# A change to a kernel

A Trainium2 kernel in raw Bass. Each change is traced through the code before it is run; then its result is given, and at the end why.

## The inputs

From the reference program:

~~~python
kernel_name = 'mk_gnn_preln_d2_gnn_r32_5f2463'
~~~

The reference program's inputs, by name, type and shape:

~~~text
x: float32 [3125, 128]
src: int32 [103125]
dst: int32 [103125]
edge_weight: float32 [103125]
L0_gnn_W_S_w: float32 [128, 128]
L0_gnn_W_S_b: float32 [128]
L0_gnn_W_N_w: float32 [128, 128]
L0_gnn_W_N_b: float32 [128]
L1_gnn_Wq: float32 [128, 128]
L1_gnn_bq: float32 [128]
L1_gnn_Wk: float32 [128, 128]
L1_gnn_bk: float32 [128]
L1_gnn_Wv: float32 [128, 128]
L1_gnn_bv: float32 [128]
L1_gnn_Ws: float32 [128, 128]
L1_gnn_bs: float32 [128]
~~~

## The kernel

This version passes the check below. Parts that the changes do not touch are left out, as marked.

~~~python
from contextlib import ExitStack
import numpy as np
import concourse.bass as bass
from concourse import mybir
ALU = mybir.AluOpType
ACT = mybir.ActivationFunctionType
AX = mybir.AxisListType.X
F32 = mybir.dt.float32
BF16 = mybir.dt.bfloat16
I32 = mybir.dt.int32
P = 128
N = 3125
D = 128
E = 103125
NT = -(-N // P)
NP = NT * P
EPS = 1e-5
CHUNK = 256
NCH = -(-E // CHUNK)
EP = NCH * CHUNK
EC = EP // P
# ... lines 22 to 36 stand in the diff
TWO = 2
BLOCKS = 4
HOTS = BLOCKS + 1
NG = QN // GP
FIELDS = 5
F_KEY, F_LO, F_W = 0, 1, 2
assert sum(n for _, n in WG) == NW
# ... lines 44 to 47 left out
PC = [(a, min(4, NT - a)) for a in range(0, NT, 4)]
NPC = len(PC)
SLOTS0 = 2 * NG
assert NPC < SLOTS0 and NPC % 2 == 1 and NT % 2 == 1
HC = 5
# ... lines 53 to 61 left out
assert sum(n for _, n in SG) == NT and NSG % 2 == 0 and LOOP_TO < NT
TG = [(a, min(4, NT - a)) for a in range(0, NT, 4)]
# ... lines 64 to 70 stand in the diff
        def sem(name):
# ... lines 72 to 78 stand in the diff
        def ps(i):
            return bank[i // 2][:, i % 2, :]
        xs = sb(outer, "xs", [P, NT, D])
        hT = sb(outer, "hT", [P, NP])
        hv = sb(outer, "hv", [P, NT, D])
        kT = sb(outer, "kT", [P, NP])
        qT = sb(outer, "qT", [P, NP])
        wts = sb(outer, "wts", [P, 6, D])
        bcol = sb(outer, "bcol", [P, 4])
        brow = sb(outer, "brow", [P, 3, D])
        ident = sb(outer, "ident", [P, P])
        ident_b = sb(outer, "ident_b", [P, P], BF16)
        ones = sb(outer, "ones", [P, P])
        mean = sb(outer, "mean", [P, NT])
        rstd = sb(outer, "rstd", [P, NT])
        flag = sb(outer, "flag", [1, 1], I32)
# ... lines 95 to 97 left out
        minus_b = sb(outer, "minus_b", [P, P], BF16)
        WS_, WN_, WQ_, WK_, WV_, WX_ = range(6)
        kt3 = kT[:].rearrange("p (t f) -> p t f", t=NT)
        hT3 = hT[:].rearrange("p (t f) -> p t f", t=NT)
        qt3 = qT[:].rearrange("p (t f) -> p t f", t=NT)
        stage_end = sem("stage_end")
        s_samp, s_dst, s_src, s_w, s_const, s_x, s_wts = (
            sem(n) for n in ("s_samp", "s_dst", "s_src", "s_w", "s_const", "s_x", "s_wts"))
        v_step = sem("v_step")
        s_ewx = sem("s_ewx")
        s_idx = sem("s_idx")
        s_chunk = [sem(f"s_chunk{g}") for g in range(len(WG))]
# ... lines 110 to 119 stand in the diff
        s_xin = sem("s_xin")
        s_xt = sem("s_xt")
        s_xtev = sem("s_xtev")
        s_init = sem("s_init")
        s_id = sem("s_id")
        s_tab = sem("s_tab")
        s_x0 = sem("s_x0")
        s_sum = sem("s_sum")
        s_std = sem("s_std")
        s_ln = sem("s_ln")
        s_xn = sem("s_xn")
        s_tp = sem("s_tp")
        s_hT = sem("s_hT")
        s_hn = sem("s_hn")
# ... lines 134 to 181 stand in the diff
        xn = sb(s2, "xn", [P, 2, HC, D])
        hc = sb(s2, "hc", [P, CW])
        stats = sb(s2, "stats", [P, HC, 6])
        mv = sb(s2, "mv", [P, HC, 2])
# ... lines 186 to 202 left out
        st = [sem("st0"), sem("st1")]
# ... lines 204 to 207 left out
        turned, l0_ev, l0_mm, l0_add, hvb_ready, acc_mm, acc_ev = (
            sem(n) for n in ("turned", "l0_ev", "l0_mm", "l0_add", "hvb_ready", "acc_mm", "acc_ev"))
# ... lines 210 to 238 left out
        def score_bank(g):
# ... lines 240 to 259 stand in the diff
            sp.dma_start(xs[0:N - full, NT - 1, :], x[full:N, :]).then_inc(s_x, 16)
            for i, w in enumerate((ws_t, wn_t, wq, wk, wv, wskip)):
                sp.dma_start(wts[:, i, :], w).then_inc(s_wts, 16)
            for i, b in enumerate((b_s, bq, bk)):
# ... lines 264 to 288 stand in the diff
                sp.dma_start(f_dnum[:], slow_iota).then_inc(fs_load, 16)
                fq = FD // P
                with sp.Fori(0, NF) as c:
                    with sp.Fori(0, NT) as h:
# ... lines 293 to 303 left out
            with sp.Else():
                def store_tile(i, v):
# ... lines 306 to 312 stand in the diff
                store_tile(NT // 2, 0)
                sp.wait_ge(st[0], 16 + 16 * (NT // 2 + 1))
                sp.wait_ge(st[1], 16 + 16 * (NT // 2))
            end_stage(sp, 2)
# ... lines 317 to 341 left out
        def _(pool):
# ... lines 343 to 351 stand in the diff
            for g, (a, n) in enumerate(WG):
                pool.wait_ge(s_idx, g + 1)
# ... lines 354 to 368 stand in the diff
                pool.wait_ge(ln_done, d + 1)
                if d >= 2:
                    pool.wait_ge(xn_turned, d - 1)
                inv, shift = (ln_c[:, d % 2, r, :].unsqueeze(2).to_broadcast([P, HC, D]) for r in range(2))
                pool.tensor_tensor(xn[:, d % 2, :, :], xs[:, d * HC:(d + 1) * HC, :], inv, ALU.mult).then_inc(xn_scaled, 1)
                pool.wait_ge(xn_scaled, d + 1)
                pool.tensor_tensor(xn[:, d % 2, :, :], xn[:, d % 2, :, :], shift, ALU.add).then_inc(xn_ready, 1)
# ... lines 376 to 402 left out
        @block.scalar
# ... lines 404 to 456 stand in the diff
            def act_piece(s, w, j):
                n = PC[j][1] * P
                at = (w + j) % 2
# ... lines 460 to 466 stand in the diff
                    with act.Fori(0, NT) as h:
                        act.wait_ge(fs_mm, c * NT + h + 1)
                        act.wait_ge(fs_free, c * NT + h + 1)
                        for a in range(2):
                            nc.scalar.activation(f_g[:, 0, a * FH:(a + 1) * FH], ps(a)[:, 0:FH], ACT.Ln,
                                                 bias=tiny_col[:, 0:1]).then_inc(fs_ev, 1)
# ... lines 473 to 481 left out
            with act.Else():
                def evacuate(t, v, uses, j):
                    u, g = j // NG, j % NG
                    if j == 0:
                        act.wait_ge(st[v], uses * 16 + 16)
                        act.wait_ge(turned, NPC * t + 1)
                    act.wait_ge(groups, 2 * NG + t * SLOTS0 + j + 1)
# ... lines 489 to 508 stand in the diff
                for j in range(NPC):
                    act_piece(NT - 1, 0, j)
            end_stage(act, 2)
            def root(d):
                act.wait_ge(ln_step, d * 3 + 3)
                nc.scalar.activation(ln_c[:, d % 2, 0, :], mv[:, :, 1], ACT.Sqrt, bias=eps_col[:, 0:1]).then_inc(ln_std, 1)
# ... lines 515 to 569 left out
        def _(dve):
            steps = [0]
            def step(ins):
                ins.then_inc(v_step, 1)
                steps[0] += 1
                dve.wait_ge(v_step, steps[0])
# ... lines 576 to 618 stand in the diff
                dve.wait_ge(v_step, steps[0])
# ... lines 620 to 654 stand in the diff
                dve.wait_ge(l0_mm, 2 + NPC * s + j + 1)
                dve.wait_ge(l0_add, NPC * s + j + 3)
                cols = slice(a * P, (a + n) * P)
                V.tensor_tensor(kT[:, cols], kT[:, cols], ps(6 + at)[:, 0:n * P], ALU.add).then_inc(l0_add, 1)
# ... lines 659 to 675 left out
            def inverse(d):
# ... lines 677 to 682 left out
                V.scalar_tensor_tensor(out=shift, in0=mv[:, :, 0], scalar=-1.0, in1=inv, op0=ALU.mult,
                                       op1=ALU.mult).then_inc(ln_done, 1)
            def dve_last_tile():
                for j in range(NPC):
                    dve_piece(NT - 1, 0, j)
# ... lines 688 to 693 stand in the diff
                V.tensor_copy(f_snum[:], f_dnum[:, 0:P]).then_inc(fs_cvt, 1)
                dve.wait_ge(fs_cvt, 3)
                dve.wait_ge(fs_exp, 1)
                def next_numbers(t, by):
                    V.tensor_scalar(t[:], t[:], float(by), None, ALU.add).then_inc(fs_num, 1)
# ... lines 699 to 718 left out
            with dve.Else():
                def quad(t, v, u, pieces, later):
                    q = t * 2 + u
                    dve.wait_ge(groups, (q + 1) * NG)
                    def along(f, n):
                        row = xt[:, f, bass.ds(q * QN, QN)].rearrange("p (m i) -> p m i", i=TWO)
                        return row.unsqueeze(2).to_broadcast([P, QN // TWO, n, TWO])
                    def table(tab, n):
                        return tab[:].unsqueeze(1).to_broadcast([P, QN // TWO, n, TWO])
                    def block(b):
                        return oh_key[:, u, :, b * KEYS:(b + 1) * KEYS, :]
                    V.tensor_tensor(block(0), along(F_KEY, KEYS), table(key_tab, KEYS), ALU.is_equal).then_inc(onehot, 1)
                    for j in pieces:
                        dve_piece(t - 2, v, j)
                    V.tensor_tensor(oh_lo[:, u, :, :, :], along(F_LO, P), table(lo_tab, P), ALU.is_equal).then_inc(onehot, 1)
                    dve.wait_ge(onehot, (t * 2 + u) * HOTS + 1)
                    for w in range(3):
                        V.tensor_tensor(block(1 + w), block(0), along(F_W + w, KEYS), ALU.mult).then_inc(onehot, 1)
                    for j in later:
                        dve_piece(t - 2, v, j)
# ... lines 739 to 747 stand in the diff
                dve_tile(NT - 1, 0, True)
                for j in range(NPC):
# ... lines 750 to 752 left out
            V.tensor_scalar(bcol[:, 3:4], bcol[:, 1:2], float(D) ** -0.5, None, ALU.mult).then_inc(s_qb, 1)
# ... lines 754 to 812 left out
                dve_step(t, t % RING, t // RING)
# ... lines 814 to 870 stand in the diff
                n = PC[j][1] * P
# ... lines 872 to 874 left out
                pe.wait_ge(l0_ev, 2 + NPC * s + j + 1)
                pe.wait_ge(l0_add, NPC + NPC * s + j + 1)
                T.matmul(ps(6 + at)[:, 0:n], hvb[:, w, :], wsb[:, at, 0:n], start=True, stop=True).then_inc(l0_mm, 1)
            def turn_sums(d):
                if d >= 1:
                    pe.wait_ge(ln_step, d * 3 - 2)
                for j in range(HC):
                    a = (d * HC + j) * P
                    ins = T.transpose(pair(0)[:, j * P:(j + 1) * P], kT[:, a:a + P], ident[:])
                ins.then_inc(r_turned, 1)
            def pe_last(j):
                if j == 4:
# ... lines 887 to 892 stand in the diff
                    if first:
                        pe.wait_ge(fs_ev, tiles_before * 4 + 4)
                    for k in range(2):
                        for a in range(2):
                            ins = T.matmul(ps(2 * k + a)[:, 0:FH], f_oh[:], f_od[:, k, a * FH:(a + 1) * FH], start=first,
# ... lines 898 to 918 left out
            with pe.Else():
# ... lines 920 to 936 left out
                def pe_turns(s, w, j):
                    if j == 0:
                        pe.wait_ge(evacs, 4 + (s + 1) * 2 * SLOTS0)
                    for piece in range(j, min(j + 2, NPC)):
                        pe_turn(s, w, piece, True)
                def pe_tile(t, v, before, two_before):
# ... lines 943 to 953 stand in the diff
                    pe_tile(i * 2, 0, True, True)
# ... lines 955 to 1043 left out
def _layout(a, pad, value):
    return np.concatenate([a, np.full((pad,) + a.shape[1:], value, a.dtype)])
def kernel(x, src, dst, edge_weight, L0_gnn_W_S_w, L0_gnn_W_S_b, L0_gnn_W_N_w, L0_gnn_W_N_b, L1_gnn_Wq, L1_gnn_bq,
           L1_gnn_Wk, L1_gnn_bk, L1_gnn_Wv, L1_gnn_bv, L1_gnn_Ws, L1_gnn_bs):
    import concourse.bacc as bacc
# ... lines 1049 to 1061 stand in the diff
        "edge_weight": _layout(np.asarray(edge_weight), EP - E, 0),
        "ids": ids.astype(np.float32),
        "consts": consts.astype(np.float32),
        "slow_iota": np.broadcast_to(np.arange(FD), (P, FD)).astype(np.float32),
# ... lines 1066 to 1078 left out
    build_gnn(nc, out=out, **args)
    res = run_bass_kernel_spmd(nc, [{f"in_{k}": v for k, v in arrays.items()}], core_ids=[0])
    return res.results[0]["out_0"]
~~~

## The check

Each version is built for the chip and then run in the instruction-level simulator with its race detector on. The run must end, and the outputs must be finite and agree with the reference within bounds. A version can fail by a data race, a semaphore race, a deadlock, NaN or inf, wrong values, a read of memory that it has not written, or a refusal by the build. The simulator fills memory that was never written with NaN and refuses most reads of bytes that still belong to an earlier tile.

## Change 1, to the kernel above

~~~diff
--- before.py
+++ after.py
@@ -22,15 +22,15 @@
 PAD_NODE = 1 << 20
 TAIL = P
 SLOTS = P
-WIN = SLOTS + 1
-REC = 8
-R_LO, R_HI, R_W = 2, 3, 4
+WORDS = 5
+W_KEY, W_LO, W_W = 0, 1, 2
 QN = 32
 NQ = NP // (2 * QN)
 NB = -(-NQ // 4)
 NW = NB
 WG = [(0, 2), (2, 3), (5, 3), (8, 3), (11, 2)]
-EARLY = 1
+LN_ACT = 17
+LN_DVE = NT - LN_ACT
 KEYS = 2 * NT
 GP = 8
 PW = 1024 // GP
@@ -64,7 +64,7 @@
 FD = 640
 NF = NP // FD
 FH = FD // 2
-def build_gnn(nc, x, dst, dst_next, dst_rows, samples, src, edge_weight, ids, consts, slow_iota,
+def build_gnn(nc, x, dst, dst_next, dst_far, dst_rows, samples, src, edge_weight, ids, consts, slow_iota,
               ws_t, wn_t, wq, wk, wv, wskip, b_s, b_n, bq, bk, bv, b_skip, out):
     outer = ExitStack()
     with outer:
@@ -72,7 +72,7 @@
             return outer.enter_context(nc.semaphore(name))
         def sb(stack, name, shape, dt=F32):
             return stack.enter_context(nc.sbuf_tensor(name, shape, dt))
-        records = nc.dram_tensor("records", (EP + TAIL, REC), BF16).ap()
+        records = nc.dram_tensor("records", (EP + TAIL, WORDS), F32).ap()
         gt = nc.dram_tensor("gt", (NT, P, NT, P), F32).ap()
         wt = nc.dram_tensor("wt", (NT, P, NT, P), F32).ap()
         bank = [outer.enter_context(nc.psum_tensor(f"bank{i}", [P, 2, 512], F32)) for i in range(4)]
@@ -110,10 +110,15 @@
         s_start = sem("s_start")
         s_win = [sem(f"s_win{g}") for g in range(len(WG))]
         s_split = sem("s_split")
+        s_part = sem("s_part")
+        s_far = sem("s_far")
+        s_hvb = sem("s_hvb")
+        s_badt = sem("s_badt")
+        s_lnd = sem("s_lnd")
+        slow_start = sem("slow_start")
         s_rec = sem("s_rec")
         s_recw = sem("s_recw")
         s_recst = sem("s_recst")
-        s_over = sem("s_over")
         s_bad = sem("s_bad")
         s_badsum = sem("s_badsum")
         s_flag = sem("s_flag")
@@ -134,48 +139,56 @@
         s_hnev = sem("s_hnev")
         def end_stage(eng, k):
             eng.drain().then_inc(stage_end, 1)
-            eng.wait_ge(stage_end, 5 * k)
+            eng.wait_ge(stage_end, 5 * (k - 1))
+        def start_slow(eng):
+            eng.drain().then_inc(slow_start, 1)
+            eng.wait_ge(slow_start, 5)
         s1 = ExitStack()
         win_stack = ExitStack()
         xt = sb(win_stack, "xt", [P, FIELDS, NB * P], BF16)
         lo_tab = sb(win_stack, "lo_tab", [P, P, TWO], BF16)
         key_tab = sb(win_stack, "key_tab", [P, KEYS, TWO], BF16)
         ctab = sb(s1, "ctab", [P, 2 * P + KEYS])
-        nid = sb(s1, "nid", [P, NW])
         samp_f = sb(s1, "samp_f", [P, NCH])
-        nmean = sb(s1, "nmean", [P, NT])
+        junk = sb(s1, "junk", [P, 6, NCH], BF16)
+        dst_i = sb(s1, "dst_i", [P, EC], I32)
+        dstn_i = sb(s1, "dstn_i", [P, EC], I32)
+        dstf_i = sb(s1, "dstf_i", [P, EC], I32)
+        odd_i = sb(s1, "odd_i", [P, EC], I32)
+        src_i = sb(s1, "src_i", [P, EC], I32)
+        w_in = sb(s1, "w_in", [P, EC])
+        src_lo = sb(s1, "src_lo", [P, EC], I32)
+        src_hi = sb(s1, "src_hi", [P, EC], I32)
+        part_b = sb(s1, "part_b", [P, 2, EC], BF16)
+        rest = sb(s1, "rest", [P, EC])
+        bad_e = sb(s1, "bad_e", [P, 2, EC])
+        rec = sb(s1, "rec", [P, EC, WORDS])
+        rpad = sb(s1, "rpad", [P, WORDS])
+        chunk = sb(s1, "chunk", [P, NW, CHUNK])
         cnt = sb(s1, "cnt", [P, NW])
         first = sb(s1, "first", [P, NW])
         first_i = sb(s1, "first_i", [P, NW], I32)
         cnt2 = sb(s1, "cnt2", [P, NW])
         start_f = sb(s1, "start_f", [P, NW])
+        bad = sb(s1, "bad", [P, 2])
+        nid = sb(s1, "nid", [P, 2, NW])
         start_i = sb(s1, "start_i", [P, NW], I32)
-        bad = sb(s1, "bad", [P, 2])
-        badsum = sb(s1, "badsum", [P, 1])
-        dst_i = sb(s1, "dst_i", [P, EC], I32)
-        dstn_i = sb(s1, "dstn_i", [P, EC], I32)
-        src_i = sb(s1, "src_i", [P, EC], I32)
-        w_in = sb(s1, "w_in", [P, EC])
-        src_lo = sb(s1, "src_lo", [P, EC], I32)
-        src_hi = sb(s1, "src_hi", [P, EC], I32)
-        t_f = sb(s1, "t_f", [P, EC])
-        rec = sb(s1, "rec", [P, EC, REC], BF16)
-        rec32 = rec[:].bitcast(F32)
-        rpad = sb(s1, "rpad", [P, REC // 2])
-        chunk = sb(s1, "chunk", [P, NW, CHUNK])
-        win = sb(s1, "win", [P, NW, WIN * REC], BF16)
-        win4 = win[:].rearrange("p k (e f) -> p k e f", f=REC)
-        win32 = win[:].bitcast(F32).rearrange("p k (e f) -> p k e f", f=REC // 2)
-        ahead = sb(s1, "ahead", [P, NW, SLOTS])
-        over = sb(s1, "over", [P, NW])
-        xin = sb(s1, "xin", [P, NB, FIELDS, SLOTS], BF16)
-        junk = xin[:].rearrange("p a b c -> p (a b c)")[:, 0:6 * NCH].rearrange("p (k c) -> p k c", k=6)
+        nmean = sb(s1, "nmean", [P, NT])
+        ln_st = sb(s1, "ln_st", [P, LN_DVE, 6])
+        ln_mv = sb(s1, "ln_mv", [P, LN_DVE, 2])
+        xin = sb(s1, "xin", [P, NW, SLOTS], BF16)
+        win = sb(s1, "win", [P, NW, SLOTS * WORDS])
+        win4 = win[:].bitcast(BF16).rearrange("p k (e f) -> p k e f", f=2 * WORDS)
+        win32 = win[:].rearrange("p k (e f) -> p k e f", f=WORDS)
         s1.close()
         s2 = ExitStack()
         oh_lo = sb(s2, "oh_lo", [P, 2, QN // TWO, P, TWO], BF16)
         oh_key = sb(s2, "oh_key", [P, 2, QN // TWO, BLOCKS * KEYS, TWO], BF16)
-        gst = sb(s2, "gst", [P, 2, NT, P])
-        wst = sb(s2, "wst", [P, 2, P * NT])
+        gst0 = sb(s2, "gst0", [P, NT, P])
+        wst0 = sb(s2, "wst0", [P, P * NT])
+        gst1 = sb(s2, "gst1", [P, NT, P])
+        wst1 = sb(s2, "wst1", [P, P * NT])
+        gst, wst = (gst0, gst1), (wst0, wst1)
         wsb = sb(s2, "wsb", [P, 2, 4 * P])
         hvb = sb(s2, "hvb", [P, 2, D])
         past_gl = sb(s2, "past_gl", [P, (P + KEYS) * (QN - TWO)], BF16)
@@ -240,20 +253,19 @@
             return bank[g % 2][:].rearrange("p a b -> p (a b)")
         def live(t):
             return not isinstance(t, int) or 0 <= t < NT
-        def xin_field(f):
-            return xin[:, :, f, :]
-        def win_field(cell):
-            return win4[:, :, 0:SLOTS, cell]
+        def window_field(b, f):
+            return xin[:, b, :] if f == F_KEY else win4[:, b, :, 2 * (W_LO + f - F_LO) + 1]
         def pair(i):
             return bank[i][:].rearrange("p a b -> p (a b)")
         @block.sync
         def _(sp):
             sp.dma_start(ctab[:], consts).then_inc(s_const, 16)
             sp.dma_start(nid[:], ids).then_inc(s_const, 16)
-            sp.dma_start(dst_i[:], dst.rearrange("(p c) -> p c", p=P)).then_inc(s_dst, 16)
-            sp.dma_start(dstn_i[:], dst_next.rearrange("(p c) -> p c", p=P)).then_inc(s_dst, 16)
             sp.dma_start(src_i[:], src.rearrange("(p c) -> p c", p=P)).then_inc(s_src, 16)
             sp.dma_start(w_in[:], edge_weight.rearrange("(p c) -> p c", p=P)).then_inc(s_w, 16)
+            sp.dma_start(dst_i[:], dst.rearrange("(p c) -> p c", p=P)).then_inc(s_dst, 16)
+            sp.dma_start(dstn_i[:], dst_next.rearrange("(p c) -> p c", p=P)).then_inc(s_far, 16)
+            sp.dma_start(dstf_i[:], dst_far.rearrange("(p c) -> p c", p=P)).then_inc(s_far, 16)
             sp.wait_ge(s_x0, 1)
             full = (NT - 1) * P
             sp.dma_start(xs[:, 0:NT - 1, :], x[0:full, :].rearrange("(t p) f -> p t f", p=P)).then_inc(s_x, 16)
@@ -264,25 +276,24 @@
                 sp.dma_start(bcol[:, i:i + 1], b.rearrange("(p a) -> p a", a=1)).then_inc(s_wts, 16)
             for i, b in enumerate((b_n, bv, b_skip)):
                 sp.dma_start(brow[:, i, :], b.rearrange("(a f) -> a f", a=1).to_broadcast([P, D])).then_inc(s_wts, 16)
-            sp.wait_ge(s_rec, 3)
-            sp.wait_ge(s_recw, 1)
-            sp.dma_start(records[0:EP, :].rearrange("(p c) f -> p c f", p=P), rec[:]).then_inc(s_recst, 16)
-            sp.dma_start(records[EP:EP + TAIL, :], rpad[:].bitcast(BF16)).then_inc(s_recst, 16)
-            sp.wait_ge(s_recst, 32)
             for s, n in ((groups, 2 * NG), (evacs, 4), (st[0], 16), (st[1], 16), (turned, NPC + 1), (l0_ev, 2),
                          (l0_mm, 2), (l0_add, NPC + 2), (masked, 2), (num_ready, RING), (mbc_ready, 1), (sub_done, 2 * NSG),
                          (pre_ready, 2), (out_ready, 2), (out_st[0], 16), (out_st[1], 16),
                          (fs_used, 1), (fs_ev, 4), (fs_free, 1)):
                 sp.sem_inc(s, n)
+            sp.wait_ge(s_rec, 3)
+            sp.wait_ge(s_recw, 2)
+            sp.dma_start(records[0:EP, :].rearrange("(p c) f -> p c f", p=P), rec[:]).then_inc(s_recst, 16)
+            sp.dma_start(records[EP:EP + TAIL, :], rpad[:]).then_inc(s_recst, 16)
             sp.wait_ge(s_flag, 1)
             slow = sp.value_load(flag[0:1, 0:1], min_val=0, max_val=1)
-            end_stage(sp, 1)
             def load_w(t, v):
                 tile = sp.snap(t) if not isinstance(t, int) else t
                 sp.wait_ge(turned, NPC * t + 1)
-                sp.dma_start(wst[:, v, :],
+                sp.dma_start(wst[v][:],
                              wt[bass.ds(tile, 1), :, :, :].rearrange("b p h n -> (b p) (h n)")).then_inc(fs_wl[v], 16)
             with sp.If(slow):
+                start_slow(sp)
                 sp.dma_start(f_i[:, 0, :], dst.rearrange("(p c) -> p c", p=P)).then_inc(fs_load, 16)
                 sp.dma_start(f_i[:, 1, :], src.rearrange("(p c) -> p c", p=P)).then_inc(fs_load, 16)
                 sp.dma_start(f_w[:], edge_weight.rearrange("(p c) -> p c", p=P)).then_inc(fs_load, 16)
@@ -306,7 +317,7 @@
                     tile = sp.snap(i * 2 + v)
                     sp.wait_ge(evacs, 4 + (i * 2 + v + 1) * (4 * NG))
                     sp.dma_start(gt[bass.ds(tile, 1), :, :, :].rearrange("b p h n -> (b p) (h n)"),
-                                 gst[:, v, :, :].rearrange("p h n -> p (h n)")).then_inc(st[v], 16)
+                                 gst[v][:].rearrange("p h n -> p (h n)")).then_inc(st[v], 16)
                 with sp.Fori(0, NT // 2) as i:
                     store_tile(i, 0)
                     store_tile(i, 1)
@@ -343,9 +354,8 @@
             pool.dma_start(samp_f[:], samples.to_broadcast([P, NCH])).then_inc(s_samp, 16)
             pool.memset(xs[:, NT - 1, :], 0.0).then_inc(s_x0, 1)
             pool.memset(ones[:], 1.0).then_inc(s_init, 1)
-            pool.memset(rpad[:, 0:1], float(PAD_NODE)).then_inc(s_init, 1)
-            pool.memset(rpad[:, 1:REC // 2], 0.0).then_inc(s_init, 1)
-            pool.memset(rec32[:, :, 3], 0.0).then_inc(s_init, 1)
+            pool.memset(rpad[:, 0:1], float(PAD_NODE * NT)).then_inc(s_init, 1)
+            pool.memset(rpad[:, 1:WORDS], 0.0).then_inc(s_init, 1)
             pool.memset(eps_col[:], EPS).then_inc(s_init, 1)
             pool.memset(tiny_col[:], TINY).then_inc(s_init, 1)
             pool.memset(steep_col[:], -STEEP).then_inc(s_init, 1)
@@ -354,15 +364,25 @@
                 for k in range(a, a + n):
                     pool.indirect_dma_start(chunk[:, k, :], None, dst_rows,
                                             bass.IndirectOffsetOnAxis(first_i[:, k:k + 1], 0)).then_inc(s_chunk[g], 16)
-            pool.wait_ge(s_recst, 32)
-            for g, (a, n) in enumerate(WG):
-                pool.wait_ge(s_start, g + 1)
-                for k in range(a, a + n):
-                    pool.indirect_dma_start(win[:, k, :], None, records,
-                                            bass.IndirectOffsetOnAxis(start_i[:, k:k + 1], 0)).then_inc(s_win[g], 16)
             pool.wait_ge(s_flag, 1)
             slow = pool.value_load(flag[0:1, 0:1], min_val=0, max_val=1)
-            end_stage(pool, 1)
+            def neighbour_features():
+                pool.wait_ge(s_wts, 16 * 12)
+                for n, (a, k) in enumerate(TG):
+                    pool.wait_ge(s_hnev, n + 1)
+                    pool.tensor_tensor(hv[:, a:a + k, :], hv[:, a:a + k, :], brow[:, 0:1, :].to_broadcast([P, k, D]),
+                                       ALU.add).then_inc(s_hvb, 1)
+            with pool.If(slow):
+                neighbour_features()
+                start_slow(pool)
+            with pool.Else():
+                pool.wait_ge(s_recst, 32)
+                for g, (a, n) in enumerate(WG):
+                    pool.wait_ge(s_start, g + 1)
+                    for k in range(a, a + n):
+                        pool.indirect_dma_start(win[:, k, :], None, records,
+                                                bass.IndirectOffsetOnAxis(start_i[:, k:k + 1], 0)).then_inc(s_win[g], 16)
+                neighbour_features()
             end_stage(pool, 2)
             pool.memset(vals[:, :, D:D + 1], 1.0)
             for d in range(NC):
@@ -404,53 +424,63 @@
         def _(act):
             act.wait_ge(s_w, 16)
             nc.scalar.activation(w_in[:], w_in[:], ACT.Exp, scale=-1.0).then_inc(s_ewx, 1)
-            act.wait_ge(s_init, 7)
-            act.wait_ge(s_dst, 32)
-            nc.scalar.copy(rec32[:, :, 0], dst_i[:]).then_inc(s_rec, 1)
-            act.wait_ge(s_split, 2)
-            nc.scalar.copy(rec[:, :, R_LO], src_lo[:]).then_inc(s_rec, 1)
-            nc.scalar.activation(rec[:, :, R_HI], src_hi[:], ACT.Identity, bias=1.0).then_inc(s_rec, 1)
-            act.wait_ge(s_init, 7)
+            act.wait_ge(s_split, 1)
+            nc.scalar.copy(rec[:, :, W_LO], src_lo[:]).then_inc(s_rec, 1)
+            for k in range(2):
+                act.wait_ge(s_part, 2 * k + 1)
+                nc.scalar.copy(rec[:, :, W_W + k], part_b[:, k, :]).then_inc(s_rec, 1)
+            act.wait_ge(s_const, 32)
+            nc.scalar.copy(lo_tab[:], ctab[:, 0:P].unsqueeze(2).to_broadcast([P, P, TWO])).then_inc(s_tab, 1)
+            nc.scalar.copy(key_tab[:], ctab[:, 2 * P:2 * P + KEYS].unsqueeze(2).to_broadcast([P, KEYS, TWO])).then_inc(s_tab, 1)
+            act.wait_ge(s_init, 6)
             act.wait_ge(s_x, 32)
-            for t in range(NT):
+            for t in range(LN_ACT):
                 nc.scalar.activation(kt3[:, t, :], xs[:, t, :], ACT.Identity, accum_out=nmean[:, t:t + 1]).then_inc(s_sum, 1)
+            for k in range(2):
+                act.wait_ge(s_badt, k + 1)
+                nc.scalar.activation(bad_e[:, k, :], bad_e[:, k, :], ACT.Identity, accum_out=bad[:, k:k + 1]).then_inc(s_bad, 1)
             act.wait_ge(s_ln, 1)
-            for t in range(NT):
+            for t in range(LN_ACT):
                 nc.scalar.activation(qt3[:, t, :], xs[:, t, :], ACT.Square, bias=nmean[:, t:t + 1],
                                      accum_out=rstd[:, t:t + 1]).then_inc(s_sum, 1)
-            act.wait_ge(s_sum, 2 * NT)
+            act.wait_ge(s_sum, 2 * LN_ACT)
+            act.wait_ge(s_lnd, 2)
             nc.scalar.activation(rstd[:], rstd[:], ACT.Sqrt, bias=eps_col[:, 0:1], scale=1.0 / D).then_inc(s_std, 1)
-            act.wait_ge(s_ln, 3)
-            for n, (a, k) in enumerate(TG):
+            act.wait_ge(s_flag, 1)
+            slow = act.value_load(flag[0:1, 0:1], min_val=0, max_val=1)
+            def normalise(n):
+                a, k = TG[n]
                 for t in range(a, a + k):
                     ins = nc.scalar.activation(kt3[:, t, :], xs[:, t, :], ACT.Relu, bias=nmean[:, t:t + 1],
                                                scale=mean[:, t:t + 1])
                 ins.then_inc(s_xn, 1)
-            def copy_turned():
-                for n, (a, k) in enumerate(TG):
-                    act.wait_ge(s_tp, n + 1)
-                    nc.scalar.copy(hT[:, a * P:(a + k) * P], ps(n % 2)[:, 0:k * P]).then_inc(s_hT, 1)
-            copy_turned()
-            act.wait_ge(s_const, 32)
-            nc.scalar.copy(lo_tab[:], ctab[:, 0:P].unsqueeze(2).to_broadcast([P, P, TWO])).then_inc(s_tab, 1)
-            nc.scalar.copy(key_tab[:], ctab[:, 2 * P:2 * P + KEYS].unsqueeze(2).to_broadcast([P, KEYS, TWO])).then_inc(s_tab, 1)
-            def take_windows(groups_):
-                for a, n in groups_:
-                    for b in range(a, a + n):
-                        act.wait_ge(s_xt, b + 1)
-                        nc.scalar.copy(xt[:, :, b * P:(b + 1) * P],
-                                       ps(4 + b % 2).bitcast(BF16)[:, 0:FIELDS * P].rearrange("p (f n) -> p f n", f=FIELDS)
-                                       ).then_inc(s_xtev, 1)
-            take_windows(WG[:EARLY])
-            act.wait_ge(s_wts, 16 * 12)
-            for j, (a, k) in enumerate(PC):
-                act.wait_ge(acc_mm, j + 1)
-                nc.scalar.activation(kT[:, a * P:(a + k) * P], ps(6 + j % 2)[:, 0:k * P], ACT.Identity,
-                                     bias=bcol[:, 0:1]).then_inc(acc_ev, 1)
-            take_windows(WG[EARLY:])
-            act.wait_ge(s_flag, 1)
-            slow = act.value_load(flag[0:1, 0:1], min_val=0, max_val=1)
-            end_stage(act, 1)
+            def copy_turned(n):
+                a, k = TG[n]
+                act.wait_ge(s_tp, n + 1)
+                nc.scalar.copy(hT[:, a * P:(a + k) * P], ps(n % 2)[:, 0:k * P]).then_inc(s_hT, 1)
+            def act_features(from_, to):
+                for n in range(from_, to):
+                    if n < len(TG):
+                        normalise(n)
+                    if n >= 1:
+                        copy_turned(n - 1)
+            def act_neighbours(from_, to):
+                for n in range(from_, to):
+                    a, k = TG[n]
+                    act.wait_ge(s_hn, n + 1)
+                    nc.scalar.copy(hv[:, a:a + k, :].rearrange("p t f -> p (t f)"), ps(6 + n % 2)[:, 0:k * D]).then_inc(s_hnev, 1)
+            def act_self(from_, to):
+                for j in range(from_, to):
+                    a, k = PC[j]
+                    act.wait_ge(acc_mm, j + 1)
+                    nc.scalar.activation(kT[:, a * P:(a + k) * P], ps(6 + j % 2)[:, 0:k * P], ACT.Identity,
+                                         bias=bcol[:, 0:1]).then_inc(acc_ev, 1)
+            def take_windows(from_, to):
+                for b in range(WG[from_][0], sum(WG[to - 1])):
+                    act.wait_ge(s_xt, b + 1)
+                    nc.scalar.copy(xt[:, :, b * P:(b + 1) * P],
+                                   ps(4 + b % 2).bitcast(BF16)[:, 0:FIELDS * P].rearrange("p (f n) -> p f n", f=FIELDS)
+                                   ).then_inc(s_xtev, 1)
             def act_hv(s, w):
                 act.wait_ge(l0_mm, NPC * s + 1)
                 nc.scalar.copy(hvb[:, w, :], hv[:, bass.ds(s, 1), :].rearrange("p t f -> p (t f)")).then_inc(hvb_ready, 1)
@@ -460,7 +490,13 @@
                 act.wait_ge(turned, NPC + 1 + NPC * s + j + 1)
                 act.wait_ge(l0_mm, NPC * s + j + 1)
                 nc.scalar.copy(wsb[:, at, 0:n], ps(4 + at)[:, 0:n]).then_inc(l0_ev, 1)
+            act.wait_ge(s_ln, 3)
+            act.wait_ge(s_wts, 16 * 12)
             with act.If(slow):
+                act_features(0, len(TG) + 1)
+                act_neighbours(0, len(TG))
+                act_self(0, NPC)
+                start_slow(act)
                 act.wait_ge(fs_load, 64)
                 nc.scalar.activation(f_w[:], f_w[:], ACT.Exp, scale=-1.0).then_inc(fs_exp, 1)
                 with act.Fori(0, NF) as c:
@@ -489,20 +525,35 @@
                     cells = pair(g % 2).rearrange("p (j c) -> p j c", c=PW)
                     node = u * 2 * QN + g * 2 * GP
                     counts = cells[:, :, 0:KEYS].rearrange("p j (s h) -> p h j s", s=2)
-                    place = gst[:, v, :, node:node + 2 * GP].rearrange("p h (j s) -> p h j s", s=2)
+                    place = gst[v][:, :, node:node + 2 * GP].rearrange("p h (j s) -> p h j s", s=2)
                     nc.scalar.activation(place, counts, ACT.Ln, bias=tiny_col[:, 0:1]).then_inc(evacs, 1)
-                    sums = wst[:, v, node * NT:(node + 2 * GP) * NT].rearrange("p (j c) -> p j c", c=KEYS)
+                    sums = wst[v][:, node * NT:(node + 2 * GP) * NT].rearrange("p (j c) -> p j c", c=KEYS)
                     nc.scalar.copy(sums, cells[:, :, KEYS:2 * KEYS]).then_inc(evacs, 1)
                 def act_tile(t, v, uses, before):
                     for j in range(SLOTS0):
                         evacuate(t, v, uses, j)
+                        if isinstance(t, int) and t == 0 and j == 3:
+                            act_neighbours(4, len(TG))
+                            take_windows(1, 3)
+                        if isinstance(t, int) and t == 0 and j == 7:
+                            act_self(0, 4)
+                            take_windows(3, 5)
+                        if isinstance(t, int) and t == 1 and j == 1:
+                            act_self(4, NPC)
+                            act.wait_ge(s_hvb, len(TG))
                         if before and j == 1:
                             act_hv(t - 1, 1 - v)
                         if before and j % 2 == 1:
                             for piece in range(j - 1, min(j + 1, NPC)):
                                 act_piece(t - 1, 1 - v, piece)
+                act_features(0, 3)
+                take_windows(0, 1)
+                act_features(3, len(TG) + 1)
+                act_neighbours(0, 4)
                 act_tile(0, 0, 0, False)
-                with act.Fori(0, NT // 2) as i:
+                act_tile(1, 1, 0, True)
+                act_tile(2, 0, 1, True)
+                with act.Fori(1, NT // 2) as i:
                     act_tile(i * 2 + 1, 1, i, True)
                     act_tile(i * 2 + 2, 0, i + 1, True)
                 act_hv(NT - 1, 0)
@@ -576,43 +627,21 @@
             V = nc.vector
             dve.wait_ge(s_samp, 16)
             dve.wait_ge(s_const, 32)
-            for g, (a, n) in enumerate(WG):
-                if g == 1:
-                    dve.wait_ge(s_src, 16)
-                    V.tensor_scalar(src_lo[:], src_i[:], P - 1, None, ALU.bitwise_and).then_inc(s_split, 1)
-                    V.tensor_scalar(src_hi[:], src_i[:], 7, None, ALU.arith_shift_right).then_inc(s_split, 1)
+            def look_up(g):
+                a, n = WG[g]
                 for k in range(a, a + n):
-                    last = V.tensor_scalar(junk[:, k - a, 0:NCH], samp_f[:], nid[:, k:k + 1], 0.0, ALU.is_lt, ALU.add,
+                    last = V.tensor_scalar(junk[:, k - a, 0:NCH], samp_f[:], nid[:, 0, k:k + 1], 0.0, ALU.is_lt, ALU.add,
                                            accum_out=cnt[:, k:k + 1])
                     steps[0] += 1
                     last.then_inc(v_step, 1)
                 dve.wait_ge(v_step, steps[0])
                 step(V.tensor_scalar(first[:, a:a + n], cnt[:, a:a + n], -1.0, 0.0, ALU.add, ALU.max))
                 V.tensor_copy(first_i[:, a:a + n], first[:, a:a + n]).then_inc(s_idx, 1)
-            dve.wait_ge(s_init, 7)
-            dve.wait_ge(s_ewx, 1)
-            step(V.tensor_copy(rec[:, :, R_W], w_in[:]))
-            step(V.tensor_tensor(t_f[:], w_in[:], rec[:, :, R_W], ALU.subtract))
-            step(V.tensor_copy(rec[:, :, R_W + 1], t_f[:]))
-            step(V.tensor_tensor(t_f[:], t_f[:], rec[:, :, R_W + 1], ALU.subtract))
-            V.tensor_copy(rec[:, :, R_W + 2], t_f[:]).then_inc(s_recw, 1)
-            dve.wait_ge(s_sum, NT)
-            V.tensor_scalar(nmean[:], nmean[:], -1.0 / D, None, ALU.mult).then_inc(s_ln, 1)
-            V.tensor_copy(ident[:], ctab[:, P:2 * P]).then_inc(s_id, 1)
-            V.tensor_copy(ident_b[:], ctab[:, P:2 * P]).then_inc(s_id, 1)
-            V.tensor_scalar(minus_b[:], ctab[:, P:2 * P], -1.0, None, ALU.mult).then_inc(s_id, 1)
-            for g, (a, n) in enumerate(WG):
-                if g == 1:
-                    dve.wait_ge(s_dst, 32)
-                    step(V.tensor_tensor(t_f[:], dstn_i[:], dst_i[:], ALU.is_lt))
-                    step(V.tensor_reduce(bad[:, 0:1], t_f[:], AX, ALU.add))
-                    dve.wait_ge(s_std, 1)
-                    V.reciprocal(mean[:], rstd[:]).then_inc(s_ln, 1)
-                    dve.wait_ge(s_ln, 2)
-                    V.tensor_tensor(nmean[:], nmean[:], mean[:], ALU.mult).then_inc(s_ln, 1)
+            def count_chunks(g):
+                a, n = WG[g]
                 dve.wait_ge(s_chunk[g], 16 * n)
                 for k in range(a, a + n):
-                    last = V.tensor_scalar(junk[:, k - a, 0:CHUNK], chunk[:, k, :], nid[:, k:k + 1], 0.0, ALU.is_lt,
+                    last = V.tensor_scalar(junk[:, k - a, 0:CHUNK], chunk[:, k, :], nid[:, 0, k:k + 1], 0.0, ALU.is_lt,
                                            ALU.add, accum_out=cnt2[:, k:k + 1])
                     steps[0] += 1
                     last.then_inc(v_step, 1)
@@ -620,35 +649,64 @@
                 step(V.scalar_tensor_tensor(out=start_f[:, a:a + n], in0=first[:, a:a + n], scalar=float(CHUNK),
                                             in1=cnt2[:, a:a + n], op0=ALU.mult, op1=ALU.add))
                 V.tensor_copy(start_i[:, a:a + n], start_f[:, a:a + n]).then_inc(s_start, 1)
+            look_up(0)
+            dve.wait_ge(s_src, 16)
+            V.tensor_scalar(src_lo[:], src_i[:], P - 1, None, ALU.bitwise_and).then_inc(s_split, 1)
+            V.tensor_scalar(src_hi[:], src_i[:], 7, None, ALU.arith_shift_right).then_inc(s_split, 1)
+            look_up(1)
+            dve.wait_ge(s_ewx, 1)
+            V.tensor_copy(part_b[:, 0, :], w_in[:]).then_inc(s_part, 1)
+            dve.wait_ge(s_part, 1)
+            V.tensor_tensor(rest[:], w_in[:], part_b[:, 0, :], ALU.subtract).then_inc(s_part, 1)
+            look_up(2)
+            dve.wait_ge(s_part, 2)
+            V.tensor_copy(part_b[:, 1, :], rest[:]).then_inc(s_part, 1)
+            dve.wait_ge(s_part, 3)
+            V.tensor_tensor(rec[:, :, W_W + 2], rest[:], part_b[:, 1, :], ALU.subtract).then_inc(s_recw, 1)
+            dve.wait_ge(s_dst, 16)
+            dve.wait_ge(s_split, 2)
+            V.scalar_tensor_tensor(out=rec[:, :, W_KEY], in0=dst_i[:], scalar=float(NT), in1=src_hi[:], op0=ALU.mult,
+                                   op1=ALU.add).then_inc(s_recw, 1)
+            look_up(3)
+            step(V.tensor_scalar(odd_i[:], dst_i[:], 1, None, ALU.bitwise_or))
+            dve.wait_ge(s_far, 32)
+            V.tensor_tensor(bad_e[:, 0, :], dstn_i[:], dst_i[:], ALU.is_lt).then_inc(s_badt, 1)
+            V.tensor_tensor(bad_e[:, 1, :], dstf_i[:], odd_i[:], ALU.is_le).then_inc(s_badt, 1)
+            look_up(4)
+            V.tensor_copy(ident[:], ctab[:, P:2 * P]).then_inc(s_id, 1)
+            V.tensor_copy(ident_b[:], ctab[:, P:2 * P]).then_inc(s_id, 1)
+            V.tensor_scalar(minus_b[:], ctab[:, P:2 * P], -1.0, None, ALU.mult).then_inc(s_id, 1)
+            dve.wait_ge(s_sum, LN_ACT)
+            V.tensor_scalar(nmean[:, 0:LN_ACT], nmean[:, 0:LN_ACT], -1.0 / D, None, ALU.mult).then_inc(s_ln, 1)
+            count_chunks(0)
+            dve.wait_ge(s_badsum, 1)
+            V.tensor_scalar(flag[:], ps(6)[0:1, 0:1], 1.0, None, ALU.min).then_inc(s_flag, 1)
+            dve.wait_ge(s_x, 32)
+            for t in range(LN_DVE):
+                last = V.bn_stats(ln_st[:, t, :], xs[:, LN_ACT + t, :])
+            step(last)
+            for t in range(LN_DVE):
+                last = V.bn_aggr(ln_mv[:, t, :], ln_st[:, t, :])
+            step(last)
+            V.tensor_scalar(nmean[:, LN_ACT:], ln_mv[:, :, 0], -1.0, None, ALU.mult).then_inc(s_lnd, 1)
+            V.tensor_scalar(rstd[:, LN_ACT:], ln_mv[:, :, 1], float(D), None, ALU.mult).then_inc(s_lnd, 1)
+            count_chunks(1)
+            count_chunks(2)
+            dve.wait_ge(s_std, 1)
+            V.reciprocal(mean[:], rstd[:]).then_inc(s_ln, 1)
+            dve.wait_ge(s_ln, 2)
+            dve.wait_ge(s_lnd, 1)
+            V.tensor_tensor(nmean[:], nmean[:], mean[:], ALU.mult).then_inc(s_ln, 1)
+            count_chunks(3)
+            count_chunks(4)
             def open_windows(g):
                 a, n = WG[g]
                 dve.wait_ge(s_win[g], 16 * n)
                 blocks = slice(a, a + n)
-                step(V.tensor_tensor(ahead[:, blocks, :], win32[:, blocks, 0:SLOTS, 0],
-                                     nid[:, blocks].unsqueeze(2).to_broadcast([P, n, SLOTS]), ALU.subtract))
-                V.scalar_tensor_tensor(out=over[:, blocks], in0=win32[:, blocks, SLOTS, 0], scalar=-1.0, in1=nid[:, blocks],
-                                       op0=ALU.add, op1=ALU.is_le).then_inc(s_over, 1)
-                V.scalar_tensor_tensor(out=xin_field(F_KEY)[:, blocks], in0=ahead[:, blocks, :], scalar=float(NT),
-                                       in1=win_field(R_HI)[:, blocks], op0=ALU.mult, op1=ALU.add).then_inc(s_xin, 1)
-                for f, cell in ((F_LO, R_LO), (F_W, R_W), (F_W + 1, R_W + 1), (F_W + 2, R_W + 2)):
-                    V.tensor_copy(xin_field(f)[:, blocks], win_field(cell)[:, blocks]).then_inc(s_xin, 1)
-            for g in range(EARLY):
-                open_windows(g)
-            dve.wait_ge(s_wts, 16 * 12)
-            for n, (a, k) in enumerate(TG):
-                dve.wait_ge(s_hn, n + 1)
-                V.tensor_tensor(hv[:, a:a + k, 0:D], ps(2 + n % 2)[:, 0:k * D].rearrange("p (t f) -> p t f", f=D),
-                                brow[:, 0:1, :].to_broadcast([P, k, D]), ALU.add).then_inc(s_hnev, 1)
-            for g in range(EARLY, len(WG)):
-                open_windows(g)
-            dve.wait_ge(s_over, len(WG))
-            step(V.tensor_reduce(bad[:, 1:2], over[:], AX, ALU.add))
-            V.tensor_reduce(badsum[:], bad[:], AX, ALU.add).then_inc(s_bad, 1)
-            dve.wait_ge(s_badsum, 1)
-            V.tensor_scalar(flag[:], ps(6)[0:1, 0:1], 1.0, None, ALU.min).then_inc(s_flag, 1)
+                V.tensor_tensor(xin[:, blocks, :], win32[:, blocks, :, W_KEY],
+                                nid[:, 1, blocks].unsqueeze(2).to_broadcast([P, n, SLOTS]), ALU.subtract).then_inc(s_xin, 1)
             dve.wait_ge(s_flag, 1)
             slow = dve.value_load(flag[0:1, 0:1], min_val=0, max_val=1)
-            end_stage(dve, 1)
             def dve_piece(s, w, j):
                 a, n = PC[j]
                 at = (w + j) % 2
@@ -688,6 +746,7 @@
                     if j == 2:
                         statistics(0)
             with dve.If(slow):
+                start_slow(dve)
                 dve.wait_ge(fs_load, 64)
                 V.tensor_copy(f_dst[:], f_i[:, 0, :]).then_inc(fs_cvt, 1)
                 V.tensor_copy(f_src[:], f_i[:, 1, :]).then_inc(fs_cvt, 1)
@@ -739,9 +798,18 @@
                 def dve_tile(t, v, two_before):
                     quad(t, v, 0, [0, 1] if two_before else [], [2, 3] if two_before else [])
                     quad(t, v, 1, [4, 5] if two_before else [], [6] if two_before else [])
+                open_windows(0)
                 dve.wait_ge(s_tab, 2)
-                dve_tile(0, 0, False)
+                dve.wait_ge(s_xtev, 1)
+                quad(0, 0, 0, [], [])
+                open_windows(1)
+                open_windows(2)
+                quad(0, 0, 1, [], [])
+                open_windows(3)
+                open_windows(4)
                 dve_tile(1, 1, False)
+                dve.wait_ge(s_xtev, NB)
+                dve.wait_ge(acc_ev, NPC)
                 with dve.Fori(1, NT // 2) as i:
                     dve_tile(i * 2, 0, True)
                     dve_tile(i * 2 + 1, 1, True)
@@ -814,57 +882,61 @@
         @block.tensor
         def _(pe):
             T = nc.tensor
-            pe.wait_ge(s_id, 3)
-            for n, (a, k) in enumerate(TG):
-                pe.wait_ge(s_xn, n + 1)
-                if n >= 2:
-                    pe.wait_ge(s_hT, n - 1)
-                for j in range(k):
-                    ins = T.transpose(ps(n % 2)[:, j * P:(j + 1) * P], kt3[:, a + j, :], ident[:])
-                ins.then_inc(s_tp, 1)
-            def turn_windows(g):
-                a, n = WG[g]
-                pe.wait_ge(s_xin, (g + 1) * FIELDS)
-                for b in range(a, a + n):
-                    if b >= 2:
-                        pe.wait_ge(s_xtev, b - 1)
-                    for f in range(FIELDS):
-                        ins = T.transpose(ps(4 + b % 2).bitcast(BF16)[:, f * P:(f + 1) * P], xin[:, b, f, :], ident_b[:])
-                    ins.then_inc(s_xt, 1)
-            for g in range(EARLY):
-                turn_windows(g)
-            pe.wait_ge(s_wts, 16 * 12)
-            for n, (a, k) in enumerate(TG):
-                pe.wait_ge(s_hT, n + 1)
-                if n >= 2:
-                    pe.wait_ge(s_hnev, n - 1)
-                for j in range(k):
-                    ins = T.matmul(ps(2 + n % 2)[:, j * D:(j + 1) * D], hT[:, (a + j) * P:(a + j + 1) * P], wts[:, WN_, :],
-                                   start=True, stop=True)
-                ins.then_inc(s_hn, 1)
-            for j, (a, k) in enumerate(PC):
-                if j >= 2:
-                    pe.wait_ge(acc_ev, j - 1)
-                T.matmul(ps(6 + j % 2)[:, 0:k * P], wts[:, WS_, :], hT[:, a * P:(a + k) * P], start=True,
-                         stop=True).then_inc(acc_mm, 1)
-            for g in range(EARLY, len(WG)):
-                turn_windows(g)
-            pe.wait_ge(s_bad, 1)
-            pe.wait_ge(acc_ev, NPC)
-            pe.wait_ge(s_init, 7)
-            T.matmul(ps(6)[0:1, 0:1], badsum[:], ones[:, 0:1], start=True, stop=True).then_inc(s_badsum, 1)
+            pe.wait_ge(s_bad, 2)
+            pe.wait_ge(s_init, 6)
+            for k in range(2):
+                ins = T.matmul(ps(6)[0:1, 0:1], bad[:, k:k + 1], ones[:, 0:1], start=k == 0, stop=k == 1)
+            ins.then_inc(s_badsum, 1)
             pe.wait_ge(s_flag, 1)
             slow = pe.value_load(flag[0:1, 0:1], min_val=0, max_val=1)
-            end_stage(pe, 1)
+            pe.wait_ge(s_id, 3)
+            def turn_features(from_, to):
+                for n in range(from_, to):
+                    a, k = TG[n]
+                    pe.wait_ge(s_xn, n + 1)
+                    if n >= 2:
+                        pe.wait_ge(s_hT, n - 1)
+                    for j in range(k):
+                        ins = T.transpose(ps(n % 2)[:, j * P:(j + 1) * P], kt3[:, a + j, :], ident[:])
+                    ins.then_inc(s_tp, 1)
+            def turn_windows(from_, to):
+                for g in range(from_, to):
+                    a, n = WG[g]
+                    pe.wait_ge(s_xin, g + 1)
+                    for b in range(a, a + n):
+                        if b >= 2:
+                            pe.wait_ge(s_xtev, b - 1)
+                        for f in range(FIELDS):
+                            ins = T.transpose(ps(4 + b % 2).bitcast(BF16)[:, f * P:(f + 1) * P], window_field(b, f), ident_b[:])
+                        ins.then_inc(s_xt, 1)
+            def pe_neighbours(from_, to):
+                pe.wait_ge(s_wts, 16 * 12)
+                for n in range(from_, to):
+                    a, k = TG[n]
+                    pe.wait_ge(s_hT, n + 1)
+                    if n >= 2:
+                        pe.wait_ge(s_hnev, n - 1)
+                    for j in range(k):
+                        ins = T.matmul(ps(6 + n % 2)[:, j * D:(j + 1) * D], hT[:, (a + j) * P:(a + j + 1) * P], wts[:, WN_, :],
+                                       start=True, stop=True)
+                    ins.then_inc(s_hn, 1)
+            def pe_self(from_, to):
+                pe.wait_ge(s_hnev, len(TG))
+                for j in range(from_, to):
+                    a, k = PC[j]
+                    if j >= 2:
+                        pe.wait_ge(acc_ev, j - 1)
+                    T.matmul(ps(6 + j % 2)[:, 0:k * P], wts[:, WS_, :], hT[:, a * P:(a + k) * P], start=True,
+                             stop=True).then_inc(acc_mm, 1)
             def pe_turn(s, w, j, by_node):
                 a, n = PC[j]
                 at = (w + j) % 2
                 pe.wait_ge(l0_ev, NPC * s + j + 1)
                 for h in range(n):
                     if by_node:
-                        tile = wst[:, w, :].rearrange("p (n h) -> p n h", h=NT)[:, :, a + h]
+                        tile = wst[w][:].rearrange("p (n h) -> p n h", h=NT)[:, :, a + h]
                     else:
-                        tile = wst[:, w, (a + h) * P:(a + h + 1) * P]
+                        tile = wst[w][:, (a + h) * P:(a + h + 1) * P]
                     ins = T.transpose(ps(4 + at)[:, h * P:(h + 1) * P], tile, ident[:])
                 ins.then_inc(turned, 1)
             def pe_product(s, w, j):
@@ -887,6 +959,10 @@
                     pe.wait_ge(l0_add, NPC + 2 + NPC * (NT - 1) + 2)
                     turn_sums(0)
             with pe.If(slow):
+                turn_features(0, len(TG))
+                pe_neighbours(0, len(TG))
+                pe_self(0, NPC)
+                start_slow(pe)
                 def edge_column(first, tiles_before=None):
                     pe.wait_ge(fs_oh, 3)
                     pe.sem_clear(fs_oh)
@@ -943,11 +1019,26 @@
                     for j in range(0, SLOTS0, 2):
                         pe_group(t, j)
                         pe_group(t, j + 1)
+                        if isinstance(t, int) and t == 0 and j == 2:
+                            pe_neighbours(4, len(TG))
+                            turn_windows(1, 3)
+                        if isinstance(t, int) and t == 0 and j == 6:
+                            pe_self(0, 4)
+                            turn_windows(3, 5)
+                        if isinstance(t, int) and t == 1 and j == 0:
+                            pe_self(4, NPC)
+                            pe.wait_ge(acc_ev, NPC)
+                            pe.wait_ge(s_xtev, NB)
                         if two_before and j == 0:
                             pe_products(t - 2, v, SLOTS0)
                         if before:
                             pe_products(t - 1, 1 - v, j)
                             pe_turns(t - 1, 1 - v, j)
+                turn_features(0, 3)
+                turn_windows(0, 1)
+                turn_features(3, len(TG))
+                pe_neighbours(0, 4)
+                pe.wait_ge(s_hT, len(TG))
                 pe_tile(0, 0, False, False)
                 pe_tile(1, 1, True, False)
                 with pe.Fori(1, NT // 2) as i:
@@ -1049,13 +1140,16 @@
     from concourse.bass_utils import run_bass_kernel_spmd
     dst_p = _layout(np.asarray(dst), EP - E + 1, PAD_NODE)
     r = np.arange(P)
-    ids = np.stack([2 * (P * k + r) for k in range(NW)], 1)
+    nodes = np.stack([2 * (P * k + r) for k in range(NW)], 1)
+    ids = np.stack([nodes, NT * nodes - 1], 1)
+    far = _layout(np.asarray(dst)[SLOTS:], EP - E + SLOTS, 2 * PAD_NODE)
     keys = np.broadcast_to(np.arange(KEYS) + 1, (P, KEYS))
     consts = np.concatenate([np.broadcast_to(r, (P, P)), np.eye(P), keys], 1)
     arrays = {
         "x": np.asarray(x),
         "dst": dst_p[:EP],
         "dst_next": dst_p[1:EP + 1],
+        "dst_far": far,
         "dst_rows": dst_p[:EP].reshape(NCH, CHUNK),
         "samples": dst_p[:EP:CHUNK][None, :],
         "src": _layout(np.asarray(src), EP - E, 0),
~~~

### Trace

1. Hunks in order.
- Constants: `REC`, `WIN` and `EARLY` go; `WORDS = 5`, `W_KEY/W_LO/W_W` and `LN_ACT = 17` come.
- Signature and DRAM: `dst_far` added; `records` becomes F32, 5 words per row.
- Semaphores: `s_part, s_far, s_hvb, s_badt, s_lnd, slow_start` added, `s_over` removed.
- `end_stage` counts one stage less; `start_slow` added; s1 buffers reordered; `gst`/`wst` split in two.
- sync: load order changed; the records store waits `s_rec` 3 and `s_recw` 2; start credits moved earlier; no stage-1 barrier.
- gpsimd: the `rec32` memset goes, leaving six `s_init` increments; gathers and the `hv` bias add move into the branches.
- scalar: record copies first, the `s_init` wait later; LayerNorm on 17 tiles; feature work as functions.
- vector: flag computed early; `bn_stats` for 8 tiles; `open_windows` is one subtract.
- tensor: flag product first; feature work placed inside tiles 0 and 1.
- Host: `ids` doubled, `dst_far` built.

2. Host data and window test. `far` has (E-128)+(EP-E+128) = EP entries, so it fits. A pair of nodes overfills a window when `dst[e+128] <= dst[e]|1`, which is what `bad_e[:, 1, :]` tests. Padding gives 2^21 against 2^20+1, so it is not flagged. The test closes.

3. Key values. `rec` key = 25·dst + src_hi. `xin` subtracts `NT * nodes - 1`, leaving 25·(dst-node)+src_hi+1, which is 1..50 inside the pair; `KEYS` is 50 and the table holds 1..50. Small integers are exact in bf16; later nodes give 51 or more and match nothing. The tail record is 2^20·25, exact in fp32. Closes.

4. Field view. `win4[..., 2 * (W_LO + f - F_LO) + 1]` for f = 1..4 is the high half of words 1..4. Low ids to 127 and the two `part_b` parts are exact there. A record window is 128·5 = 640 words, equal to `win[:, k, :]`. The largest start is E = 103125, ending at 103253, below EP+TAIL = 103296. In bounds.

5. Do s2 writes now hit live s1 bytes, the stage-1 barrier being gone? Approximate sums from the printed lists, relative to the common base: ctab 0, samp_f 1224, junk 2836, dst_i 7672, dstn 10896, dstf 14120, odd 17344, src_i 20568, w_in 23792, src_lo 27016, src_hi 30240, part_b 33464, rest 36688, bad_e 39912, rec 46360, rpad 62480, chunk 62500, small ones from 75812, xin 76592, win 79920 to 113200. In s2: oh_lo 0, oh_key 16384, gst0 41984, wst0 54784, gst1 67584, wst1 80384, wsb 93184, hvb 97280.
- `oh_lo`/`oh_key` end at 41984, below xin and win. Their old readers are the vector engine itself and scalar copies finished before `s_bad`, `s_tab` 2 and the flag.
- gst0/wst0 cover rec, rpad and parts of bad_e and chunk. The store finishes before `pool.wait_ge(s_recst, 32)`, hence before `s_win`, and all five `count_chunks` precede `open_windows(0)`. Ordered.
- gst1 and wst1 cover xin and win. The scalar engine writes them in tile 1, after `take_windows(3, 5)` at t = 0, j = 7 has waited `s_xt` 13. Ordered.

6. Record producers. `s_part`: part 0 gives 1, rest 2, part 1 gives 3. Scalar waits 1 and 3, vector waits 1, 2 and 3. `s_rec` reaches 3 from scalar and `s_recw` 2 from vector, so `rec` is complete when sync stores it.

7. The same store has a second DMA: `sp.dma_start(records[EP:EP + TAIL, :], rpad[:])`. Who writes `rpad`, and what orders it? gpsimd does, by `pool.memset(rpad[:, 0:1], float(PAD_NODE * NT)).then_inc(s_init, 1)` and the next memset, its second and third `s_init` increments. Sync never waits `s_init`, so the order must come through its other waits.
- `sp.wait_ge(s_x0, 1)`: the increment is on the `xs` memset, which precedes both `rpad` memsets in the stream. It says nothing of them.
- `s_rec` 3: before its three increments the scalar engine waits `s_w` 16, `s_split` 1, `s_part` 1 and `s_part` 3. Its `act.wait_ge(s_init, 6)` comes later, after the two table copies. Formerly `act.wait_ge(s_init, 7)` stood before the first `s_rec` copy and supplied this order; that wait has moved.
- `s_recw` 2: before it the vector engine waits `s_samp`, `s_const`, `s_src`, `s_ewx`, `s_part`, `s_dst`, `s_split` and its own `v_step`. The removed `dve.wait_ge(s_init, 7)` was the other path. `s_samp` belongs to a DMA that gpsimd issues before any memset, so it does not cover `rpad`.

8. Can a later gpsimd product reach vector early? `s_chunk` is produced after the memsets, but `count_chunks(0)` stands after both `s_recw` increments. The flag also follows them. The sync stream is printed whole from its first DMA to this store and has no other wait. The write and read of `rpad` are therefore unordered. The Trainium skill's architecture page says engines run in parallel and synchronize only through semaphores.

9. Would timing hide it? The memsets are short and probably land long before the store, so the bytes would probably be right. A detector that judges by ordering reports the pair regardless of times. A read of unwritten `rpad` would need gpsimd to be very late.

10. Rest of vector and tensor. The six printed memsets match the waits for 6. The flag chain: 17 `s_sum`, then `s_ln` 1; `s_badt` to `s_bad` 2, to the product, to `s_badsum`, to `s_flag`; no wait closes a circle. `ln_mv` variance times D meets `scale=1.0 / D`, so `rstd` agrees between the two engines' tiles.

11. PSUM. `ps(i)` is one 2 KiB bank; `pe_neighbours` and `pe_self` use ps(6), ps(7), with `s_hnev` 7 waited between them. `turn_windows` uses ps(4), ps(5) behind `s_xtev`. Groups use ps(0) to ps(3) after `s_hT` 7. No conflict found.

12. Orders in tile 0. Tensor at j = 2 has issued groups 0..3 before `pe_neighbours(4, ...)`; scalar evacuates 0..3 and then copies those neighbours. At j = 6, groups 0..7 match scalar's j = 7. No deadlock shows. On the slow path the records store is not awaited before s1 bytes are reused, but that needs a raised flag.

13. Weighing: the one firm fault is the `rpad` memset against the tail store, present on every schedule as a missing order and met early, before the flag. Wrong values or a read of unwritten memory would follow only from an unlikely delay. The forecast is a data race on SBUF.

Verdict before the run: it fails with a data race (chance of passing: 8 in 100).

### Result

The version failed with a data race.

~~~text
RaceCondition: Single-core race (core 0)
READ(rpad) without proper synchronization with prior op WRITE(rpad) which is Pool instruction #8, but this READ is only synchronized with Pool instructions through #6. The current op is SDMA packets on HWDGE queue of SP (qSPDynamicHW) engines 0,1,2,3,4,5,6,7,8,9,10,11,12,13,14,15 (#22 on engine 0).
Prior Instruction I-352 :  PL Memset out=[dt.float32@rpad_set:[[5, 128], [1, 1]]] mode=Const constant=1271398400  update:S[s_init]++1
Current Instruction I-96 :  SP DMACopy out=[dt.float32@records_set+515840:[[5, 128], [1, 5]]] in=[dt.float32@rpad_set:[[5, 128], [1, 5]]] queue=qSPDynamicHW mode=Copy oob_is_err=True cce_op=AluOpType.bypass single_packet=False ant_dge_precooked=True  update:S[s_recst]+=16
~~~

## Trying a fix

Step 7 found this fault. The memset constant 1271398400 is the fp32 pattern of `float(PAD_NODE * NT)`: Pool #8 fills `rpad[:, 0:1]`, while SP's tail store, I-96, is ordered only through #6. SP needs `s_init`; waiting for all six keeps the count unambiguous. Step 12's unawaited slow-path store gets `s_recst`.

~~~diff
--- before.py
+++ after.py
@@ -284,4 +284,5 @@
             sp.wait_ge(s_rec, 3)
             sp.wait_ge(s_recw, 2)
+            sp.wait_ge(s_init, 6)
             sp.dma_start(records[0:EP, :].rearrange("(p c) f -> p c f", p=P), rec[:]).then_inc(s_recst, 16)
             sp.dma_start(records[EP:EP + TAIL, :], rpad[:]).then_inc(s_recst, 16)
@@ -294,4 +295,5 @@
                              wt[bass.ds(tile, 1), :, :, :].rearrange("b p h n -> (b p) (h n)")).then_inc(fs_wl[v], 16)
             with sp.If(slow):
+                sp.wait_ge(s_recst, 32)
                 start_slow(sp)
                 sp.dma_start(f_i[:, 0, :], dst.rearrange("(p c) -> p c", p=P)).then_inc(fs_load, 16)
~~~

Both `rpad` memsets increment `s_init` before it reaches 6, so the tail store now follows them. The six printed memsets give exactly 6, and none of them waits for the records store, so no circle forms. The `s_recst` wait sits in the slow branch and matches its two stores of 16. The remaining risk is a later race hidden by this early stop, in the interleaved features or the reused s1 bytes; the printed orders look sound. Chance of passing: 79 in 100.

The patched version passed the check.

The run confirms that waiting for `s_init` 6 removes the reported race on the checked path; the patched version was not run on a chip. It cures the fault, with slightly more order than needed: a count of 3 covers both `rpad` memsets, and the other three are also awaited. The slow-branch `s_recst` wait was not tested alone, and its need rests partly on left-out slow buffers. The change's early flag and interleaving stay.

## Why change 1 failed

A DMA that reads bytes another engine wrote needs a chain of semaphore waits from that write to the DMA's issue. The rule comes from the code and the message; the Trainium skill's architecture page agrees that engines synchronize only through semaphores. Before the change, waits for `s_init` 7 ahead of `s_rec` and `s_recw` carried that order. A chip could be harmed too, since gathers reaching up to row 103252 read tail rows; wrong bytes there: not run.

The trace in hindsight. Step 7 decided it, by following `rpad` back through each SP wait; step 8 closed the remaining paths.

One step is false. Step 5 says "gst1 and wst1 cover xin and win". `win` spans about 79920 to 113200, while `wst1` ends at 93184; `wsb` and `hvb` lie over part of the rest.

The result settles step 9's doubt: the checker reports the missing order itself. Step 12's slow-path doubt is met in the patched version by `sp.wait_ge(s_recst, 32)` before `start_slow(sp)`; no result shown tests that path, and which bytes it reuses rests partly on left-out lines.

To carry over. When a change moves or removes a semaphore wait on one engine, list every buffer whose order reached a third engine through that wait; here the `rpad` store on SP had been covered only through the scalar and vector `s_init` waits.
